# A change to a kernel

A Trainium2 kernel in Tile for eight cores. Each change is traced through the code before it is run; then its result is given, and at the end why.

## The inputs

From the reference program:

~~~python
kernel_name = 'mk_adj_preln_d2_adj_128_77babb'
~~~

The reference program's inputs, by name, type and shape, before any split over the cores:

~~~text
x: bfloat16 [8, 2048, 128]
adj: bfloat16 [2048, 2048]
L0_gnn_Theta1: bfloat16 [640, 128]
L0_gnn_bias: bfloat16 [128]
L1_gnn_w: bfloat16 [128, 128]
L1_gnn_a_src: bfloat16 [128]
L1_gnn_a_dst: bfloat16 [128]
~~~

## The kernel

This version passes the check below.

~~~python
from concourse import mybir, bass, libnrt
A = mybir.AluOpType
AF = mybir.ActivationFunctionType
BF = mybir.dt.bfloat16
F32 = mybir.dt.float32
E = mybir.EngineType
NB = 16
EPS = 1e-5
SAFE = 13.0
def input_shard_spec():
    return {"x": (("core_a", "core_b", "hbm"), None, None)}
def route(arm, dst_rank):
    lg = arm.logical - arm.logical % 8 + dst_rank
    lg %= libnrt.TRN2_NUM_CORES_PER_NODE
    pd = libnrt.logical_to_physical_core_id(lg, arm.node_id_4, trn_type="TRN2")
    ps = arm.pa.phys
    pa = libnrt.PhysicalAddress.from_phys(pd)
    assert pd // 8 == ps // 8
    return pa, libnrt.get_dma_mask_from_physical(ps, pd)
def arrivals(arm, dst_rank):
    n = 0
    base = arm.logical - arm.logical % 8
    pd = libnrt.logical_to_physical_core_id((base + dst_rank) % 128, arm.node_id_4, trn_type="TRN2")
    for r in range(1, 8):
        ps = libnrt.logical_to_physical_core_id((base + r) % 128, arm.node_id_4, trn_type="TRN2")
        n += libnrt.get_dma_mask_from_physical(ps, pd).bit_count()
    return n
def kernel(tc, ins, outs):
    nc = tc.nc
    x, adj = ins["x"], ins["adj"]
    out = outs[0]
    pid = nc.partition_id()
    def rows(ap):
        return ap.rearrange("(c p t) f -> p c t f", c=4, t=4)
    groups = [list(range(8))]
    with tc.sbuf_pool(name="sb", bufs=1) as sb, tc.sbuf_pool(name="wk", bufs=3) as wk, \
            tc.psum_pool(name="pp", bufs=2) as pp:
        xs = sb.tile([128, NB, 128], BF, name="xs")
        adjs = sb.tile([128, NB, 2048], BF, name="adjs")
        a = [adjs[:, k, :] for k in range(NB)]
        a2 = [adjs[:, 2 * k:2 * k + 2, :].rearrange("p a b -> p (a b)") for k in range(NB // 2)]
        th = sb.tile([128, 5, 128], BF, name="th")
        wext = sb.tile([128, 129], BF, name="wext")
        bias = sb.tile([128, 128], BF, name="bias")
        zer = sb.tile([128, 512], BF, name="zer")
        nc.vector.memset(zer[:], 0.0)
        asd = sb.tile([128, 2, 128], BF, name="asd")
        for c in range(4):
            nc.sync.dma_start(out=xs[:, 4 * c:4 * c + 4, :], in_=rows(x[0])[:, c])
        av = rows(adj)
        for k in range(NB):
            if k < NB - 1:
                nc.sync.dma_start(out=a[k], in_=av[:, k // 4, k % 4])
            else:
                for q in range(4):
                    nc.sync.dma_start(out=a[k][:, 512 * q:512 * q + 512], in_=av[:, k // 4, k % 4, 512 * q:512 * q + 512])
            if k == 2:
                nc.sync.dma_start(out=bias[:], in_=ins["L0_gnn_bias"].rearrange("(a f) -> a f", a=1).to_broadcast([128, 128]))
                nc.sync.dma_start(out=th[:], in_=ins["L0_gnn_Theta1"].rearrange("(m f) o -> f m o", m=5))
        nc.sync.dma_start(out=wext[:, 0:128], in_=ins["L1_gnn_w"][:, :])
        nc.sync.dma_start(out=asd[:, 0, :], in_=ins["L1_gnn_a_src"].rearrange("(a f) -> a f", a=1).to_broadcast([128, 128]))
        nc.sync.dma_start(out=asd[:, 1, :], in_=ins["L1_gnn_a_dst"].rearrange("(a f) -> a f", a=1).to_broadcast([128, 128]))
        evt = sb.tile([128, 8, 512], BF, name="evt")
        idn = sb.tile([128, 128], BF, name="idn")
        nc.gpsimd.memset(idn[:], 0.0)
        nc.gpsimd.affine_select(out=idn[:], in_=idn[:], pattern=[[-1, 128]], compare_op=A.not_equal,
                                fill=1.0, base=0, channel_multiplier=1)
        mone = sb.tile([128, 1], F32, name="mone")
        nc.gpsimd.memset(mone[:], -1.0)
        epst = sb.tile([128, 1], F32, name="epst")
        nc.gpsimd.memset(epst[:], EPS)
        def layernorm(src, dst, nd):
            n = src.shape[1]
            st = wk.tile([128, 4, 6], F32, name="st")
            mv = wk.tile([128, 4, 2], F32, name="mv")
            for t in range(n):
                nc.vector.bn_stats(st[:, t, :], src[:, t, :])
                nc.vector.bn_aggr(mv[:, t, :], st[:, t, :])
            rs = wk.tile([128, 4], F32, name="rs")
            nc.scalar.activation(rs[:, 0:n], mv[:, 0:n, 1], AF.Ln, bias=epst[:])
            nc.scalar.activation(rs[:, 0:n], rs[:, 0:n], AF.Exp, scale=-0.5)
            if nd < n:
                nm = wk.tile([128, 4], F32, name="nm")
                nc.vector.scalar_tensor_tensor(nm[:, nd:n], mv[:, nd:n, 0], -1.0, rs[:, nd:n], A.mult, A.mult)
            if nd:
                tmp = wk.tile([128, 4, 128], BF, name="lnt", bufs=1)
                for t in range(nd):
                    nc.vector.tensor_scalar(tmp[:, t, :], src[:, t, :], mv[:, t, 0:1], rs[:, t:t + 1], A.subtract, A.mult)
                nc.vector.tensor_scalar(dst[:, 0:nd, :], tmp[:, 0:nd, :], 0.0, None, A.max)
            for t in range(nd, n):
                nc.scalar.activation(dst[:, t, :], src[:, t, :], AF.Relu, bias=nm[:, t:t + 1], scale=rs[:, t:t + 1])
        nc.scalar.preload_act_table_set("natural_log_exp_and_others")
        h0 = [sb.tile([128, 4, 128], BF, name=f"h0_{c}") for c in range(4)]
        h0T = [sb.tile([128, 8, 128], BF, name=f"h0T_{c}") for c in range(2)]
        with tc.manual_schedule(engines={mybir.EngineType.Activation}):
            for c in range(4):
                layernorm(xs[:, 4 * c:4 * c + 4, :], h0[c][:], 4 if c == 0 else 2)
        t24 = wk.tile([128, 128], F32, name="t24", bufs=1)
        nc.vector.tensor_tensor(t24[:], th[:, 2, :], th[:, 4, :], A.add)
        thA = sb.tile([128, 128], BF, name="thA")
        nc.vector.tensor_tensor(thA[:], th[:, 0, :], t24[:], A.subtract)
        thB = sb.tile([128, 128], BF, name="thB")
        nc.vector.tensor_tensor(thB[:], th[:, 1, :], th[:, 3, :], A.add)
        thC = sb.tile([128, 128], BF, name="thC")
        nc.vector.tensor_scalar(thC[:], t24[:], 2.0, None, A.mult)
        mB = [sb.tile([128, 4, NB, 128], BF, name=f"mB{jc}") for jc in range(4)]
        wv = [a[k].rearrange("p (c q t) -> p c t q", c=4, t=4) for k in range(NB)]
        p1T = [sb.tile([128, 512], BF, name=f"p1T{c}") for c in range(4)]
        p1v = [p1T[c][:].rearrange("p (q t) -> p t q", t=4) for c in range(4)]
        xb = sb.tile([128, NB, 128], BF, name="xb")
        with tc.psum_pool(name="p1", bufs=1) as p1:
            acc = [p1.tile([128, 512], F32, name=f"acc{q}") for q in range(4)]
            for w in range(10):
                nc.tensor.matmul(acc[w % 4][:], lhsT=zer[:, 0:128], rhs=zer[:], start=True, stop=True)
            ms = tc.manual_schedule(engines={E.PE, E.DVE, E.Activation, E.Pool})
            Z = h0
            pz = [None] * 4
            def zB(c):
                pz[c] = pp.tile([128, 4, 128], F32, name=f"pz{c}", tag="pz" if c < 2 else "pt")
                for t in range(4):
                    nc.tensor.matmul(pz[c][:, t, :], lhsT=h0T[c // 2][:, 4 * (c % 2) + t, :], rhs=thB[:], start=(t == 0), stop=False,
                                     skip_group_check=True)
            mo = sb.tile([128, 4, 8, 128], BF, name="mo")
            par, sub = pid % 2, pid // 2
            def maskT(g):
                pt = pp.tile([128, 4, 2, 128], BF, name="pt")
                for m in range(2):
                    own = adjs[:, bass.ds(4 * g + 2 * m + par, 1), :].rearrange("p a (c q t) -> p c t (a q)", c=4, t=4)
                    for jc in range(4):
                        nc.tensor.transpose(pt[:, jc, m, :], own[:, jc, bass.ds(sub, 1), :].rearrange("p a q -> p (a q)"), idn[:])
                nc.vector.tensor_scalar(mo[:, :, 2 * g:2 * g + 2, :], pt[:], 0.0, None, A.is_gt)
            for k in range(NB):
                if k == NB - 1:
                    ms.__enter__()
                for q in range(4):
                    nc.tensor.matmul(acc[q][:], lhsT=h0[k // 4][:, k % 4, :], rhs=a[k][:, 512 * q:512 * q + 512],
                                     start=(k == 0), stop=(k == NB - 1))
                if k in (3, 7, 11):
                    maskT(k // 4)
                if k in (4, 5):
                    h = k - 4
                    pt = pp.tile([128, 8, 128], BF, name="pt")
                    for j in range(8):
                        nc.tensor.transpose(pt[:, j, :], h0[2 * h + j // 4][:, j % 4, :], idn[:])
                    nc.scalar.copy(h0T[h][:], pt[:])
                if k in (6, 7, 8, 9):
                    c = k - 6
                    px = pp.tile([128, 4, 128], F32, name="px", tag="pz")
                    for t in range(4):
                        nc.tensor.matmul(px[:, t, :], lhsT=h0T[c // 2][:, 4 * (c % 2) + t, :], rhs=thA[:], start=(t == 0), stop=True,
                                         skip_group_check=True)
                    for t in range(4):
                        nc.vector.tensor_tensor(xb[:, 4 * c + t, :], px[:, t, :], bias[:], A.add)
                if k in (10, 11, 12, 13):
                    zB(k - 10)
            def zC(c, ev):
                for t in range(4):
                    nc.tensor.matmul(pz[c][:, t, :], lhsT=p1v[c][:, t, :], rhs=thC[:], start=False, stop=True,
                                     skip_group_check=True)
                if ev:
                    ev(Z[c][:], pz[c][:])
                else:
                    nc.vector.tensor_copy(Z[c][:, 0:2, :], pz[c][:, 0:2, :])
                    nc.scalar.copy(Z[c][:, 2:4, :], pz[c][:, 2:4, :])
            cc_cm = tc.collective(replica_groups=groups, shared_outs=[m[:] for m in mB], sems=4)
            cc = cc_cm.__enter__()
            def bcast(jc):
                cc.remote_dma_broadcast_einops(mB[jc][:].rearrange("p j (h m) f -> p (j h) (m f)", h=2),
                                               mo[:, jc].rearrange("p a b -> p (a b)"),
                                               remote_sem=cc.sems[jc], repeat="R p f -> S p R f")
            nc.vector.tensor_copy(p1T[0][:], acc[0][:])
            nc.scalar.copy(p1T[1][:], acc[1][:])
            nc.vector.tensor_copy(p1T[2][:], acc[2][:])
            nc.scalar.copy(p1T[3][:, 0:256], acc[3][:, 0:256])
            zC(0, nc.scalar.copy)
            nc.vector.tensor_copy(p1T[3][:, 256:512], acc[3][:, 256:512])
            zC(1, nc.vector.tensor_copy)
            zC(2, nc.scalar.copy)
            zC(3, None)
        wa = sb.tile([128, 2], F32, name="wa")
        wsb = sb.tile([128, 128], BF, name="wsb")
        wsq = sb.tile([128, 4], BF, name="wsq")
        safe = sb.tile([128, 1], F32, name="safe")
        unsafe = sb.tile([128, 1], mybir.dt.int32, name="unsafe")
        flag = []
        def avec():
            for q in range(2):
                tmp = wk.tile([128, 128], F32, name="wtmp", bufs=1)
                nc.vector.tensor_tensor(tmp[:], wext[:, 0:128], asd[:, q, :], A.mult)
                nc.vector.reduce_sum(wa[:, q:q + 1], tmp[:], axis=mybir.AxisListType.X)
            nc.vector.memset(wsb[:], 1.0)
            nc.vector.tensor_tensor(wsq[:, 0:2], wa[:], wa[:], A.mult)
        def guard():
            pf = pp.tile([128, 2], F32, name="pf", tag="pt")
            nc.tensor.matmul(pf[:], lhsT=wsb[:], rhs=wsq[:, 0:2], start=True, stop=True)
            nc.vector.reduce_sum(safe[:], pf[:], axis=mybir.AxisListType.X)
            nc.vector.tensor_scalar(safe[:], safe[:], SAFE, None, A.is_le)
            nc.vector.tensor_scalar(unsafe[:], safe[:], -1.0, 1.0, A.mult, A.add)
            nc.vector.tensor_scalar(wa[:], wa[:], safe[:], None, A.mult)
            nc.vector.tensor_scalar(wext[:, 0:128], wext[:, 0:128], safe[:], None, A.mult)
            nc.vector.tensor_copy(wext[:, 128:129], wa[:, 1:2])
            nc.vector.tensor_scalar(wsb[:], wsb[:], wa[:, 0:1], None, A.mult)
        x1all = sb.tile([128, NB, 128], F32, name="x1")
        x1 = [x1all[:, 4 * c:4 * c + 4, :] for c in range(4)]
        hh = [sb.tile([128, 4, 129], BF, name=f"hh{c}") for c in range(4)]
        dq = [sb.tile([128, 4], F32, name=f"dq{c}") for c in range(4)]
        dv = [sb.tile([128, 4], F32, name=f"dv{c}") for c in range(4)]
        r = sb.tile([128, 4, 512], BF, name="r")
        h2T = [p1T[c][:].rearrange("p (a b) -> p a b", a=4) for c in range(4)]
        pzs, lns, sd = {}, {}, {}
        order = [[(u, k) for u in range(2) for k in range(17)],
                 [(u, k) for ks in (range(12), range(12, 17)) for u in range(2) for k in ks]]
        def hop2(g, lo, hi):
            c, h = g // 2, g % 2
            if lo == 0:
                pzs[g] = pp.tile([128, 2, 128], F32, name="pz")
            for n, (u, k) in list(enumerate(order[g == 0]))[lo:hi]:
                t = 2 * h + u
                o = pzs[g][:, u, :]
                if k < NB:
                    nc.tensor.matmul(o, lhsT=wv[k][:, c, t, :], rhs=Z[k // 4][:, k % 4, :], start=(n == 0), stop=False, skip_group_check=True)
                else:
                    nc.tensor.matmul(o, lhsT=idn[:], rhs=xb[:, 4 * c + t, :], start=False, stop=True, skip_group_check=True)
        def xv(g):
            return x1[g // 2][:, 2 * (g % 2):2 * (g % 2) + 2, :]
        def post1(g):
            nc.vector.scalar_tensor_tensor(xv(g), pzs[g][:], 0.0, xs[:, 2 * g:2 * g + 2, :], A.max, A.add)
            st = wk.tile([128, 4, 6], F32, name="st")
            mv = wk.tile([128, 4, 2], F32, name="mv")
            for t in range(2):
                nc.vector.bn_stats(st[:, t, :], xv(g)[:, t, :])
            for t in range(2):
                nc.vector.bn_aggr(mv[:, t, :], st[:, t, :])
            rs = wk.tile([128, 4], F32, name="rs")
            lns[g] = mv, rs
        def post1b(g):
            mv, rs = lns[g]
            nc.scalar.activation(rs[:, 0:2], mv[:, 0:2, 1], AF.Ln, bias=epst[:])
            nc.scalar.activation(rs[:, 0:2], rs[:, 0:2], AF.Exp, scale=-0.5)
        def post2(g):
            mv, rs = lns[g]
            nm = wk.tile([128, 4], F32, name="nm")
            nc.vector.scalar_tensor_tensor(nm[:, 0:2], mv[:, 0:2, 0], -1.0, rs[:, 0:2], A.mult, A.mult)
            h2 = wk.tile([128, 2, 128], BF, name="h2", bufs=3)
            for t in range(2):
                nc.scalar.activation(h2[:, t, :], xv(g)[:, t, :], AF.Relu, bias=nm[:, t:t + 1], scale=rs[:, t:t + 1])
            lns[g] = h2
        def post3(g):
            c, h = g // 2, g % 2
            pt = pp.tile([128, 2, 128], BF, name="pt")
            for t in range(2):
                nc.tensor.transpose(pt[:, t, :], lns[g][:, t, :], idn[:])
            nc.scalar.copy(h2T[c][:, 2 * h:2 * h + 2, :], pt[:])
        def post4(g, between=None):
            c, h = g // 2, g % 2
            b = slice(2 * h, 2 * h + 2)
            ps = pp.tile([128, 258], F32, name="ps", tag="pt")
            for t in range(2):
                nc.tensor.matmul(ps[:, 256 + t:257 + t], lhsT=h2T[c][:, 2 * h + t, :], rhs=wext[:, 128:129], start=True, stop=True)
            nc.tensor.matmul(ps[:, 0:256], lhsT=wsb[:], rhs=h2T[c][:, b, :].rearrange("p a b -> p (a b)"), start=True, stop=True)
            if between:
                between()
            ph = pp.tile([128, 2, 128], F32, name="ph", tag="pt")
            for t in range(2):
                nc.tensor.matmul(ph[:, t, :], lhsT=h2T[c][:, 2 * h + t, :], rhs=wext[:, 0:128], start=True, stop=True)
            nc.scalar.activation(dq[c][:, b], ps[:, 256:258], AF.Exp, scale=0.8)
            nc.scalar.activation(r[:, c].rearrange("p (h m q) -> p m h q", h=2, m=2)[:, h], ps[:, 0:256].rearrange("p (h q) -> p h q", h=2),
                                 AF.Exp, scale=0.8)
            nc.scalar.activation(dv[c][:, b], ps[:, 256:258], AF.Exp, scale=0.2)
            sd[g] = ph
        def post5(g, act=False):
            c, h = g // 2, g % 2
            for t in range(2):
                o, v = hh[c][:, 2 * h + t, 0:128], dv[c][:, 2 * h + t:2 * h + t + 1]
                if act or t == 1:
                    nc.scalar.activation(o, sd[g][:, t, :], AF.Copy, scale=v)
                else:
                    nc.vector.tensor_scalar(o, sd[g][:, t, :], v, None, A.mult)
            nc.scalar.copy(hh[c][:, 2 * h:2 * h + 2, 128], dv[c][:, 2 * h:2 * h + 2])
        spare = [evt[:].rearrange("p a b -> p (a b)")]
        def ts(jc, ics, b0=0, b1=4, h=None):
            ni = len(ics)
            if h is None:
                if ni == 2:
                    tt = spare.pop()
                else:
                    tt = wk.tile([128, 2048], BF, name="tt", bufs=3)[:]
                tt = tt[:, 0:2048 * ni].rearrange("p (n j f) -> p n j f", n=ni, j=4)
                h = {"tt": tt}
                for n, ic in enumerate(ics):
                    h[ic] = (mB[jc][:].rearrange("p j (h c m) f -> p c j h (m f)", h=2, c=4)[:, ic],
                             tt[:, n].rearrange("p j (h f) -> p j h f", h=2))
            for t in range(b0, b1):
                nc.vector.tensor_scalar(h["tt"][:, :, t, :], r[:, ics[0]:ics[-1] + 1, :], dq[jc][:, t:t + 1], 1.0, A.mult, A.max)
            return h
        zed = {}
        def zs(jc, ics, b0=0, b1=4, h=None):
            h = ts(jc, ics, 0, 0) if h is None else h
            for t in range(b0, b1):
                nc.scalar.activation(h["tt"][:, :, t, :], r[:, ics[0]:ics[-1] + 1, :],
                                     AF.Relu, scale=dq[jc][:, t:t + 1], bias=mone[:])
            for ic in ics:
                zed[jc, ic] = h[ic][1]
            return h
        def tm(h, ic, eng=None, b=slice(0, 4), z=False, i=slice(0, 256)):
            m, w = h[ic][0][:, b, :, i], h[ic][1][:, b, :, i]
            (eng or nc.vector).tensor_tensor(w if z else m, m, w, A.mult)
        def P(jc, jb, ic, ib):
            return mB[jc][:, jb, 8 * (ib % 2) + 2 * ic + ib // 2, :]
        pg = {}
        done = {}
        def gat(ic, jcs, p2, half=(0, 1)):
            if ic not in pg:
                pool, tag = [(p2, "pg0"), (p2, "pg1"), (pp, "pz"), (pp, "pt")][ic]
                pg[ic] = [pool.tile([128, 2, 129], F32, name=f"pg{ic}_{h}", tag=tag) for h in range(2)]
                done[ic] = [0, 0]
            for jc in jcs:
                jc, z = jc if isinstance(jc, tuple) else (jc, False)
                for h in half:
                    done[ic][h] += 1
                for jb in range(4):
                    for t in range(4):
                        if t // 2 in half:
                            n = done[ic][t // 2]
                            nc.tensor.matmul(pg[ic][t // 2][:, t % 2, :], lhsT=zed[jc, ic][:, jb, t % 2, 128 * (t // 2):128 * (t // 2) + 128] if z else P(jc, jb, ic, t),
                                             rhs=hh[jc][:, jb, :], start=(n == 1 and jb == 0 and t % 2 == 0),
                                             stop=(n == (4 if ic < 2 else 6) and jb == 3), skip_group_check=True)
        res = {}
        tmps, rcs = {}, {}
        def fin1(ic, hs=None):
            if ic not in tmps:
                tmps[ic] = wk.tile([128, 4, 128], F32, name="fint", bufs=1)
                rcs[ic] = wk.tile([128, 4], F32, name="rc")
            rc = rcs[ic]
            for h in range(2) if hs is None else [hs]:
                nc.vector.reciprocal(rc[:, 2 * h:2 * h + 2], pg[ic][h][:, :, 128])
                for t in range(2):
                    b = 2 * h + t
                    nc.scalar.activation(tmps[ic][:, b, :], pg[ic][h][:, t, 0:128], AF.Copy, scale=rc[:, b:b + 1])
        def slow():
            wide = a2
            d, e = [wide[k].bitcast(F32) for k in range(2)]
            ng, ar = wide[2][:, 0:2048], wide[2][:, 2048:4096]
            hs = wide[3][:, 0:2048].rearrange("p (k f) -> p k f", f=128)
            pe = wide[3][:, 2048:4096]
            pT = wide[4][:, 0:2048].rearrange("p (k f) -> p k f", f=128)
            w0, wr, ones = [wide[4][:, 2048 + 128 * n:2176 + 128 * n] for n in range(3)]
            aa = wide[4][:, 2432:2688].rearrange("p (q f) -> p q f", q=2)
            ws = wide[4][:, 2688:2689]
            v2 = wide[4][:, 2816:4096].bitcast(F32)
            tmp, wv2, sc, mx = v2[:, 0:128], v2[:, 128:130], v2[:, 130:130 + NB], v2[:, 150:152]
            nc.sync.dma_start(out=w0, in_=ins["L1_gnn_w"][:, :])
            for q, n in enumerate(["L1_gnn_a_src", "L1_gnn_a_dst"]):
                nc.sync.dma_start(out=aa[:, q, :], in_=ins[n].rearrange("(a f) -> a f", a=1).to_broadcast([128, 128]))
                nc.vector.tensor_tensor(tmp, w0, aa[:, q, :], A.mult)
                nc.vector.reduce_sum(wv2[:, q:q + 1], tmp, axis=mybir.AxisListType.X)
            nc.vector.tensor_copy(ws, wv2[:, 0:1])
            nc.vector.memset(ones, 1.0)
            nc.vector.tensor_scalar(wr, ones, wv2[:, 1:2], None, A.mult)
            for c in range(4):
                p = pp.tile([128, 4, 128], F32, name="pd", tag="pt")
                nc.tensor.matmul(p[:].rearrange("p a b -> p (a b)"), lhsT=wr, rhs=h2T[c][:, :, :].rearrange("p a b -> p (a b)"), start=True, stop=True)
                nc.vector.tensor_copy(d.rearrange("p (c q t) -> p c t q", c=4, t=4)[:, c], p[:])
                p = pp.tile([128, 4, 128], F32, name="pd", tag="pt")
                for t in range(4):
                    nc.tensor.matmul(p[:, t, :], lhsT=h2T[c][:, t, :], rhs=w0, start=True, stop=True)
                nc.vector.tensor_copy(hs[:, 4 * c:4 * c + 4, :], p[:])
            pv = pe.rearrange("p (c q t) -> p c t q", c=4, t=4)
            p = pp.tile([128, NB], F32, name="pc", tag="pt")
            for k in range(NB):
                nc.tensor.matmul(p[:, k:k + 1], lhsT=h2T[k // 4][:, k % 4, :], rhs=ws, start=(k == 0), stop=True, skip_group_check=True)
            nc.vector.tensor_copy(sc[:, 0:NB], p[:])
            with tc.For_i(0, NB) as k:
                nc.sync.dma_start(out=ar, in_=adj.rearrange("(s t) w -> s t w", t=4)[bass.ds((k // 4) * 128, 128), bass.ds(k % 4, 1), :]
                                  .rearrange("s a w -> s (a w)"))
                nc.vector.tensor_scalar(e, d, sc[:, bass.ds(k, 1)], None, A.add)
                nc.vector.scalar_tensor_tensor(e, e, 0.2, e, A.mult, A.max)
                nc.vector.tensor_scalar(ng, ar, 0.0, -1e38, A.is_le, A.mult)
                nc.vector.tensor_tensor(e, e, ng, A.add)
                nc.vector.reduce_max(mx[:, 0:1], e, axis=mybir.AxisListType.X)
                nc.vector.tensor_scalar(mx[:, 0:1], mx[:, 0:1], -1.0, None, A.mult)
                nc.scalar.activation(pe, e, AF.Exp, bias=mx[:, 0:1])
                nc.vector.reduce_sum(mx[:, 1:2], pe, axis=mybir.AxisListType.X)
                nc.vector.reciprocal(mx[:, 1:2], mx[:, 1:2])
                for b in range(2):
                    p = pp.tile([128, 8, 128], BF, name="pq", tag="pt")
                    for j in range(8):
                        nc.tensor.transpose(p[:, j, :], pv[:, 2 * b + j // 4, j % 4, :], idn[:])
                    nc.vector.tensor_copy(pT[:, 8 * b:8 * b + 8, :], p[:])
                p = pp.tile([128, 128], F32, name="po", tag="pt")
                for j in range(NB):
                    nc.tensor.matmul(p[:], lhsT=pT[:, j, :], rhs=hs[:, j, :], start=(j == 0), stop=(j == NB - 1))
                xk = x1all[:, bass.ds(k, 1), :].rearrange("p a f -> p (a f)")
                nc.vector.scalar_tensor_tensor(xk, p[:], mx[:, 1:2], xk, A.mult, A.add)
        def fin2(ic, h=None):
            if ic not in res:
                res[ic] = wk.tile([128, 4, 128], BF, name="res", bufs=4)
            b = slice(0, 4) if h is None else slice(2 * h, 2 * h + 2)
            nc.vector.tensor_tensor(res[ic][:, b, :], tmps[ic][:, b, :], x1[ic][:, b, :], A.add)
        def fin(ic, h):
            if ic not in res:
                res[ic] = wk.tile([128, 4, 128], BF, name="res", bufs=4)
            rc = wk.tile([128, 4], F32, name="rc")
            nc.vector.reciprocal(rc[:, 0:2], pg[ic][h][:, :, 128])
            for t in range(2):
                b = 2 * h + t
                nc.vector.scalar_tensor_tensor(res[ic][:, b, :], pg[ic][h][:, t, 0:128], rc[:, t:t + 1],
                                               x1[ic][:, b, :], A.mult, A.add)
        ov = out[:, :, :].rearrange("r (c p t) f -> c r p (t f)", c=4, t=4)
        def send(ic, lo=0, hi=4, sem=None):
            sem = ex[0].sems[ic if sem is None else sem]
            lo, hi = 128 * lo, 128 * hi
            src = res[ic][:].rearrange("p a b -> p (a b)")[:, lo:hi]
            for arm in tc.SwitchCoreId([E.Pool], n=256):
                if arm.logical % 8:
                    pa, mask_ = route(arm, 0)
                    ex[0].remote_dma(ev[ic][:, arm.logical % 8, lo:hi], src, remote_sem=sem, pid=pa.pnc, routing_id=pa.rid,
                                     dma_engine_mask=mask_)
                else:
                    if ic == 0:
                        ex[0].wait_entry_barrier(synchronizes=ev)
                    ex[0].wait_inc(sem, arrivals(arm, 0), acquire=[ev[ic][:, 1:8, lo:hi]])
            nc.sync.dma_start(out=ov[ic][0][:, lo:hi], in_=src, cond=pid == 0)
            nc.sync.dma_start(out=ov[ic][1:8, :, lo:hi].rearrange("r p f -> p r f"), in_=ev[ic][:, 1:8, lo:hi], cond=pid == 0)
        ex = []
        ev = [v.rearrange("p (r f) -> p r f", r=8) for v in a2[0:3]] + [evt[:]]
        with tc.psum_pool(name="p2", bufs=2) as p2:
            PL = nc.gpsimd
            maskT(3)
            for jc in range(4):
                bcast(jc)
            avec()
            hop2(0, 0, 34)
            H = {}
            def tsq(key, jc, ics, j0, j1):
                for t in range(j0, j1):
                    def f(t=t):
                        H[key] = ts(jc, ics, t, t + 1, H.get(key))
                    yield f
            def arrive(jc):
                return 0, 0, lambda: cc.wait_inc(cc.sems[jc], 16, acquire=[mB[jc][:]])
            queue = [(.26, 1, f) for f in tsq("00", 0, [0], 0, 4)]
            queue += [arrive(0), (0, 1, lambda: tm(H["00"], 0, PL))]
            queue += [(.26, 2, f) for f in tsq("10", 1, [0], 0, 2)]
            queue += [arrive(1), (0, 2, lambda: tm(H["10"], 0, PL, slice(0, 2)))]
            queue += [(.26, 3, f) for f in tsq("10", 1, [0], 2, 4)]
            queue += [(0, 3, lambda: tm(H["10"], 0, PL, slice(2, 4)))]
            queue += [(.26, 3, f) for f in tsq("01", 0, [1], 0, 4)]
            queue += [(0, 3, lambda: tm(H["01"], 1, PL))]
            queue += [(.26, 3, f) for f in tsq("11", 1, [1], 0, 4)]
            queue += [(.57, 3, lambda b=b: tm(H["11"], 1, b=slice(b, b + 2))) for b in (0, 2)]
            queue += [(.4, 4, f) for f in tsq("2", 2, [0, 1], 0, 2)]
            queue += [(.4, 5, f) for f in tsq("2", 2, [0, 1], 2, 4)]
            queue += [arrive(2), (0, 5, lambda: tm(H["2"], 1, PL))]
            queue += [(.57, 5, lambda b=b: tm(H["2"], 0, b=slice(b, b + 2))) for b in (0, 2)]
            def work(budget, half):
                while queue and queue[0][1] <= half and budget >= queue[0][0] - .05:
                    c, _, f = queue.pop(0)
                    f()
                    budget -= c
            for g in range(7):
                post1(g)
                if g > 0:
                    work(1.2, g - 2)
                    hop2(g + 1, 0, 10)
                    if g == 2:
                        flag.append(nc.values_load(unsafe[0:1, 0:1], min_val=0, max_val=1))
                    post3(g - 1)
                    post1b(g)
                    hop2(g + 1, 10, 20)
                    post4(g - 1)
                    post2(g)
                    work(.6, g - 2)
                    post5(g - 1)
                    hop2(g + 1, 20, 34)
                    if g < 6:
                        work(.6, g - 1)
                else:
                    post1b(g)
                    post2(g)
                    hop2(g + 1, 0, 30)
                    guard()
                    hop2(g + 1, 30, 34)
            post1(7)
            spare.extend(a2[3:])
            gat(0, [0], p2)
            post3(6)
            post1b(7)
            gat(0, [1], p2, (0,))
            post4(6)
            post2(7)
            gat(2, [0], p2)
            post3(7)
            gat(0, [1], p2, (1,))
            work(9, 5)
            post4(7, lambda: gat(1, [0], p2, (0,)))
            gat(1, [0], p2, (1,))
            cc.wait_inc(cc.sems[3], 16, acquire=[mB[3][:]])
            post5(6, True)
            post5(7, True)
            gat(2, [2], p2)
            gat(0, [2], p2)
            gat(1, [1], p2)
            T3 = ts(3, [0, 1])
            T0 = zs(0, [2, 3])
            tm(T3, 0)
            gat(0, [3], p2)
            tm(T3, 1)
            with tc.If(flag[0], preferred_fallthrough_block=True):
                slow()
            fin1(0)
            T1 = ts(1, [2, 3], 0, 3)
            fin2(0)
            ts(1, [2, 3], 3, 4, T1)
            tm(T0, 2, PL, slice(0, 2), z=True)
            cc_cm.__exit__(None, None, None)
            cc_cm = tc.collective(replica_groups=groups, shared_outs=ev, sems=6)
            ex.append(cc_cm.__enter__())
            tm(T0, 2, PL, slice(2, 4), z=True)
            gat(1, [2, 3], p2)
            send(0)
            T2 = zs(2, [2, 3], 0, 2)
            tm(T0, 3, PL, slice(0, 2), z=True)
            tm(T1, 2)
            fin1(1)
            zs(2, [2, 3], 2, 4, T2)
            gat(3, [0, 2], p2)
            T4 = ts(3, [2, 3])
            fin2(1)
            tm(T4, 2)
            tm(T2, 2, z=True)
            tm(T0, 3, PL, slice(2, 4), z=True)
            send(1)
            tm(T1, 3, PL, slice(0, 2))
            tm(T1, 3, PL, slice(2, 4))
            gat(2, [1, (0, True)], p2)
            gat(3, [(0, True)], p2, (0,))
            gat(2, [3], p2)
            gat(3, [(0, True)], p2, (1,))
            gat(2, [(2, True)], p2, (0,))
            gat(2, [(2, True)], p2, (1,))
            tm(T4, 3)
            fin1(2, 0)
            tm(T2, 3, i=slice(0, 128), z=True)
            fin2(2, 0)
            send(2, 0, 2)
            gat(3, [3], p2)
            fin1(2, 1)
            tm(T2, 3, i=slice(128, 256), z=True)
            fin2(2, 1)
            send(2, 2, 4, 5)
            gat(3, [1, (2, True)], p2, (0,))
            gat(3, [1, (2, True)], p2, (1,))
            fin(3, 0)
            send(3, 0, 2)
            fin(3, 1)
            send(3, 2, 4, 4)
        ms.__exit__(None, None, None)
        cc_cm.__exit__(None, None, None)
~~~

## The check

Each version is built for the chip and then run in the instruction-level simulator with its race detector on. The run must end, and the outputs must be finite and agree with the reference within bounds. A version can fail by a data race, a semaphore race, a deadlock, NaN or inf, wrong values, a read of memory that it has not written, or a refusal by the build. The simulator fills memory that was never written with NaN and refuses most reads of bytes that still belong to an earlier tile. Tile gives a tile its slot at its first write; tiles of one tag take their slots in the order in which the code first writes them, while other ready work may be reordered; a deadlock over slots is found when the kernel is built. The race detector takes semaphore waits and drains, with what follows from them, as order. Queue order serves between TensorE's matmuls and transposes, except in the row-tile case below; on another engine it does not order a compute instruction's write after an earlier compute instruction's read, whatever the distance. It also counts as data races, when nothing orders them, two engines on one PSUM bank and 32-partition quadrant, reads included; two matmuls from different row tiles of one tiling mode into one bank and quadrant; and two Pool instructions in which different Q7 cores both read or both write the same 16 partitions, the cores being counted from each operand's start partition. A wait on an engine's compute instruction covers its earlier compute instructions. Most reads of SBUF or PSUM bytes last written under another tensor's name are refused, padding included.

## Change 1, to the kernel above

~~~diff
--- before.py
+++ after.py
@@ -426,11 +426,12 @@
         ev = [v.rearrange("p (r f) -> p r f", r=8) for v in a2[0:3]] + [evt[:]]
         with tc.psum_pool(name="p2", bufs=2) as p2:
             PL = nc.gpsimd
+            hop2(0, 0, 12)
             maskT(3)
             for jc in range(4):
                 bcast(jc)
             avec()
-            hop2(0, 0, 34)
+            hop2(0, 12, 34)
             H = {}
             def tsq(key, jc, ics, j0, j1):
                 for t in range(j0, j1):
@@ -461,7 +462,7 @@
             for g in range(7):
                 post1(g)
                 if g > 0:
-                    work(1.2, g - 2)
+                    work(.9 if g < 6 else .6, g - 2)
                     hop2(g + 1, 0, 10)
                     if g == 2:
                         flag.append(nc.values_load(unsafe[0:1, 0:1], min_val=0, max_val=1))
@@ -470,7 +471,7 @@
                     hop2(g + 1, 10, 20)
                     post4(g - 1)
                     post2(g)
-                    work(.6, g - 2)
+                    work(.35, g - 2)
                     post5(g - 1)
                     hop2(g + 1, 20, 34)
                     if g < 6:
~~~

### Trace

1. Hunks in order.
 - Hunk 1: `hop2(0, 0, 34)` becomes `hop2(0, 0, 12)` ahead of `maskT(3)` and `hop2(0, 12, 34)` after `avec()`. It touches tags "pz" and "pt" of `pp`, `adjs`, `Z` and `mo`.
 - Hunk 2: the first `work` budget drops from 1.2 to .9, or .6 at g = 6.
 - Hunk 3: the second budget drops from .6 to .35. Both move queue entries later: `ts`, `tm`, `arrive`, and with them the order of `spare.pop()`.

2. Hunk 1, accumulation. For g = 0 the list is `order[1]`: 24 entries (u 0 then u 1, k 0..11), then ten more. The slice [0:12] is u = 0, k 0..11, and `lo == 0` allocates `pzs[0]`. Entry 12 is u = 1, k = 0, with `start=(n == 0)` false. The bank's bits were cleared by entry 0 and column block u = 1 is unwritten, so by the Trainium skill's PSUM page it overwrites. The transposes of `maskT(3)` in between go to a "pt" bank, so they clear no bits of this one.

3. Hunk 1, slots. Does the early part deadlock? `pzs[0]` takes the "pz" slot of `pz[0]`, released by `zC(0, nc.scalar.copy)`. Entries 0..11 read `Z[0..2]`, all evicted by earlier code. `maskT(3)` takes a "pt" slot of `pz[2]`, freed by the copy of `zC(2, …)`. Nothing upstream needs `maskT(3)`, so no cycle exists.

4. Hunks 2 and 3: the queue by hand. Numbered entries: 1-4 "00"; 5 arrive(0); 6 tm; 7-8 "10"; 9 arrive(1); 10 tm; 11-12 "10"; 13 tm; 14-17 "01"; 18 tm; 19-22 "11"; 23-24 tm at .57; 25-28 "2" at .4; 29 arrive(2); 30-32 tm.
 - g = 1: nothing, halves too low.
 - g = 2: `work(.6, 1)` pops 1, 2 (.08 left).
 - g = 3: .9 pops 3-6; .35 stops on half 2; .6 pops 7-10.
 - g = 4: .6 at half 3 pops 11-13.
 - g = 5: .9 pops 14-16 (.12 left); .35 pops 17, 18; .6 pops 19, 20.
 - g = 6: .6 pops 21, 22 (.08 left); .35 is below .52, so 23 stays.

5. Are the gathers still fed? `gat(0, [0], p2)` needs entries 5, 6 and `gat(0, [1], p2, (0,))` needs 9, 10, 13; all are popped in the loop. `work(9, 5)` then drains 23-32 at a cost of 1.14 + 1.6 + 1.14 = 3.88, before `gat(1, [1], p2)` and `gat(2, [2], p2)`. No gather reads an unweighted mask by mistake.

6. Which buffer does "2" get? `tt = spare.pop()` runs for `ni == 2`. With the old budgets: g = 5 pops 14-18, then 19, 20, then 21, 22; g = 6 pops 23, 24 with 1.2, and 25 with .6. So "2" was allocated while `spare` held only `evt`. Now entry 25 runs inside `work(9, 5)`, after `spare.extend(a2[3:])`, when `spare` is [evt, a2[3], …, a2[7]].

7. New pops: "2" gets a2[7], T3 a2[6], T0 a2[5], T1 a2[4], T2 a2[3], and T4 gets `evt`. Before, T4 got a2[3]. Does `slow()` clash? It uses `wide[0]` to `wide[4]`; only "2", T3 and T0 are live across it, in a2[7], a2[6], a2[5]. That closes. T1 and T2 are written after the If.

8. Is `evt` free for T4? `ev = [...] + [evt[:]]` makes it `ev[3]`, the landing buffer of `send(3)`. The second collective is entered with `shared_outs=ev` after T1's `ts`, and `wait_entry_barrier(synchronizes=ev)` runs in `send(0)` on core 0. `T4 = ts(3, [2, 3])` comes after that: DVE writes all 4096 elements per partition of `evt`, and `tm(T4, 2)` and `tm(T4, 3)` read them.

9. Does anything order a peer's `send(3, 0, 2)` behind core 0's `tm(T4, 3)`? The peer issues `ex[0].remote_dma(ev[3][:, r, lo:hi], …)` after its own `fin(3, 0)`; the printed permission from core 0 is the collective's entry, which precedes T4. The only later waits on core 0, `ex[0].wait_inc(sem, arrivals(arm, 0), …)`, order core 0 behind arrivals, not the reverse. The first collective was exited earlier. So remote writes into `evt` rows 1..7 and core 0's DVE writes and reads of the same bytes are unordered, however late the peers happen to be.

10. Weighing. Hunk 1 holds, the gathers hold, and no slot cycle appears. The deciding change is the shifted `spare.pop()`. The race holds on every schedule because it is a lack of order, not timing. If the data lands late the values stay right, so wrong values rank lower; a builder objection to local writes on a shared buffer cannot be read from the lines. A data race on `evt` between peers' DMA writes and core 0's T4 accesses is forecast.

Verdict before the run: it fails with a data race (chance of passing: 6 in 100).

### Result

The version failed with a data race.

~~~text
concourse.bass_interp.WorkerRaceCondition: Worker process crashed during simulation: 1 (exit code 1)
Worker 1 raised bass_rust.RaceCondition: Multi-core race on evt_146: prior op issued by core 1, current op issued by core 0 (detected on core 0)
WRITE(evt_146) without proper synchronization with prior op WRITE(evt_146) that updates collective_7_88 to 40, but this WRITE only waited on collective_7_88 >= 0.
Prior Instruction I-2724 :  PL RemoteDMAHostgenTriggerAnt wait:S[monotonic_255]>=R[Pool_monotonic_255_cnt] out=[dt.bfloat16@evt_146_set+512:[[4096, 128], [1, 256]]] in=[dt.bfloat16@res_2713_set:[[512, 128], [1, 256]]] local_sem_update=SyncUpdate(sync_type='semaphore', id=123, ant_name='DMAHOSTGEN2_88', update_mode='sem-add-imm', update_value=16, update_reg=None) dma_engine_masks=[65535] alu_ops=[0] n_srcs=[1] n_dsts=[1] dst_core_ids=[4] dst_routing_ids=[0] dst_write_sems=[108] dst_write_sem_names=['collective_7_88'] src_core_ids=[256] src_read_sems=[256] src_read_sem_names=['']  layer=timed_ke [cut]
Current Instruction I-1784 : DVE TensorScalarPtr out=[dt.bfloat16@evt_146_set+512:[[4096, 128], [2048, 2], [1, 512]]] in=[dt.bfloat16@r_503_set+1024:[[2048, 128], [1, 1024]], dt.float32@dq3_498_set+1:[[4, 128], [1, 1]], 1] op0=AluOpType.mult reverse0=False op1=AluOpType.max reverse1=False apply_transpose=False is_tensor_scalar_addr=False is_scalar_tensor_tensor=False is_tensor_tensor_scan=False negate_second_output=False  layer=timed_kernel
Prior Instruction Traceback:
File "kernel.py", line 556, in kernel
send(3, 0, 2)
File "kernel.py", line 417, in send
ex[0].remote_dma(ev[ic][:, arm.logical % 8, lo:hi], src, remote_sem=sem, pid=pa.pnc, routing_id=pa.rid,
~~~

## Trying a fix

Steps 6 to 9 found it. The current write, I-1784, is T4's `t = 1`: `dq3` at +1, `r` at +1024, `evt` at +512. Core 1's I-2724 fills those columns. Buffer "2" must take `evt` before `spare.extend(a2[3:])`, whatever the budgets.

~~~diff
--- before.py
+++ after.py
@@ -433,5 +433,5 @@
             avec()
             hop2(0, 12, 34)
-            H = {}
+            H = {"2": ts(2, [0, 1], 0, 0)}
             def tsq(key, jc, ics, j0, j1):
                 for t in range(j0, j1):
~~~

The empty range emits nothing and only pops `evt`; `H.get(key)` then hands it to entry 25. Its last reads, entries 30 to 32, precede the second collective's entry. T3, T0, T1, T2 and T4 take a2[7] down to a2[3], as in the passing kernel, so `slow()` stays clear. The early `hop2` part keeps its sums and slots. What remains is a second fault behind the race, in the delayed queue or the split hop; the recount shows none. Chance of passing: 91 in 100.

The patched version passed the check.

The pass confirms that fixing the first pop ends the reported race; the patched version was not run on a chip. It cures the fault, adds no wait and keeps all three hunks, which no run tested singly. "must take `evt`" is too strong: T3 could, being last read before the second entry. "fills those columns" overstates: I-2724 writes 256 of the 512 from +512. Naming each buffer at its `ts` would also mend it.

## Why change 1 failed

The rule, of which the message reports the case of two writes, is that a remote write and a local read or write of the same bytes must be ordered. An entry barrier covers only the local uses that come before it. Before the change, "2" popped `evt` at g = 6, and its last reads came before the second collective was entered; T4 had `a2[3]`. With the budgets of hunks 2 and 3, "2" pops only after the list has grown, so T4 pops `evt` and uses it after that entry.

In the code a peer issues `send(3)` only after its own T4 work, so harm would need core 0 to lag by that stretch. The printed lines do not show that this happens on a chip, but nothing in them rules it out.

The trace in hindsight. The forecast was right, and by the real cause. Steps 6 to 9 decided it. The queue walk of step 4 and the old-budget pops of step 6 recount correctly, as does 3.88 in step 5.

Step 7 is false in "only "2", T3 and T0 are live across it": "2" is last read in `work(9, 5)` and T3 in `tm(T3, 1)`, both before `tc.If`, so of these only T0, in `a2[5]`, is live. The finding stands without it. Step 1 is wrong in two details: by the walks no `arrive` entry moves to another `work` call, and the order of the pops stays; what changes is that "2" pops after `spare.extend(a2[3:])`.

The message settles the open doubt of step 10: a data race is reported, not a builder refusal. The patched version keeps hunk 1 of the change and passes, which agrees with steps 2 and 3.

To carry over. When a change moves work past a point where a free list of buffers grows, replay every pop in order and check whether a buffer that peers later write remotely is now written or read locally after the entry barrier, with nothing that orders the peers' writes behind that use.
